# A change to a kernel

A Trainium2 kernel in raw Bass. Each change is traced through the code before it is run; then its result is given, and at the end why.

## The inputs

From the reference program:

~~~python
kernel_name = 'mk_xattn_ffn_d4_seqx_r8_9ba4a2'
~~~

The reference program's inputs, by name, type and shape:

~~~text
x: float32 [4, 256, 128]
ctx_768: float32 [4, 1601, 96]
mask_BxS_bf1: bool [4, 256]
mask_BxS2_bf1: bool [4, 1601]
mask_BxS_bk0: bool [4, 256]
L0_xattn_Wq: float32 [128, 128]
L0_xattn_Wk: float32 [96, 128]
L0_xattn_Wv: float32 [96, 128]
L0_xattn_W_film_in: float32 [128, 256]
L0_xattn_b_film_in: float32 [256]
L0_xattn_W_film_out: float32 [128, 256]
L0_xattn_b_film_out: float32 [256]
L0_xattn_g_norm_in: float32 [128]
L0_xattn_b_norm_in: float32 [128]
L0_xattn_g_norm_out: float32 [128]
L0_xattn_b_norm_out: float32 [128]
L0_xattn_g_ffn: float32 [128]
L0_xattn_b_ffn: float32 [128]
L0_xattn_W1: float32 [128, 512]
L0_xattn_b1: float32 [512]
L0_xattn_W2: float32 [512, 128]
L0_xattn_b2: float32 [128]
L0_xattn_log_dt: float32 [128]
L0_xattn_A_re: float32 [128, 64]
L0_xattn_A_im: float32 [128, 64]
L0_xattn_C_re: float32 [128, 64]
L0_xattn_C_im: float32 [128, 64]
L0_xattn_D_skip: float32 [128]
L0_xattn_mod_gate: float32 []
L0_ffn_Wq: float32 [128, 128]
L0_ffn_bq: float32 [128]
L0_ffn_Wk: float32 [128, 128]
L0_ffn_bk: float32 [128]
L0_ffn_Wv: float32 [128, 128]
L0_ffn_bv: float32 [128]
L0_ffn_Wo: float32 [128, 128]
L0_ffn_bo: float32 [128]
L0_ffn_router_w: float32 [128, 1]
L0_ffn_router_b: float32 [1]
L0_ffn_W1: float32 [4, 128, 512]
L0_ffn_b1: float32 [4, 512]
L0_ffn_W2: float32 [4, 512, 128]
L0_ffn_b2: float32 [4, 128]
L0_ffn_ln1_g: float32 [128]
L0_ffn_ln1_b: float32 [128]
L0_ffn_ln2_g: float32 [128]
L0_ffn_ln2_b: float32 [128]
L1_xattn_prompt: float32 [1, 64, 128]
L1_xattn_w_prompt: float32 [128, 96]
L1_xattn_w_img: float32 [128, 96]
L1_xattn_w_q: float32 [128, 512]
L1_xattn_w_k: float32 [96, 512]
L1_xattn_w_v: float32 [96, 512]
L1_xattn_w_out: float32 [512, 128]
L1_xattn_b_out: float32 [128]
L1_ffn_shared_w1: float32 [512, 128]
L1_ffn_shared_b1: float32 [512]
L1_ffn_shared_w2: float32 [128, 512]
L1_ffn_shared_b2: float32 [128]
L1_ffn_router_w: float32 [8, 128]
L1_ffn_router_b: float32 [8]
L1_ffn_spec_w1: float32 [8, 512, 128]
L1_ffn_spec_b1: float32 [8, 512]
L1_ffn_spec_w2: float32 [8, 128, 512]
L1_ffn_spec_b2: float32 [8, 128]
L2_xattn_Wq: float32 [128, 128]
L2_xattn_Wkv: float32 [256, 96]
L2_ffn_gate_w: float32 [128, 8]
L2_ffn_gate_b: float32 [8]
L2_ffn_w1: float32 [8, 128, 128]
L2_ffn_b1: float32 [8, 128]
L2_ffn_w2: float32 [8, 128, 128]
L2_ffn_b2: float32 [8, 128]
L2_ffn_w3: float32 [8, 128, 128]
L2_ffn_b3: float32 [8, 128]
L3_xattn_Wq: float32 [128, 128]
L3_xattn_Wk: float32 [128, 96]
L3_xattn_Wv: float32 [128, 96]
L3_xattn_Wo: float32 [128, 128]
L3_ffn_Wg: float32 [128, 8]
L3_ffn_Ws1: float32 [128, 256]
L3_ffn_Ws3: float32 [128, 256]
L3_ffn_Ws2: float32 [256, 128]
L3_ffn_We1: float32 [8, 128, 256]
L3_ffn_We3: float32 [8, 128, 256]
L3_ffn_We2: float32 [8, 256, 128]
~~~

## The kernel

This version passes the check below. Parts that the changes do not touch are left out, as marked.

~~~python
from contextlib import ExitStack
import concourse.bass as bass
from concourse import mybir
F32 = mybir.dt.float32
BF16 = mybir.dt.bfloat16
I32 = mybir.dt.int32
U32 = mybir.dt.uint32
ALU = mybir.AluOpType
ACT = mybir.ActivationFunctionType
AX = mybir.AxisListType
P = 128
B, T, D = 4, 256, 128
NT = T // P
S2, DC = 1601, 96
CT = (S2 + P - 1) // P
LAST = S2 - (CT - 1) * P
CH = 401
S2P = 4 * CH
EPS = 1e-5
TOPK, H0, DH0 = 32, 4, 32
# ... lines 21 to 25 left out
MARK = -3.0e38
# ... lines 27 to 49 left out
def build_in(nc, dram, ctx):
    def sb(name, shape, dt=F32):
        return ctx.enter_context(nc.sbuf_tensor(name, shape, dt))
    signal = {}
    def s(name):
        if name not in signal:
            signal[name] = ctx.enter_context(nc.semaphore(name))
        return signal[name]
    def lasting(name):
        return ctx.enter_context(nc.semaphore(name))
    weights_in = lasting("weights_in")
    setup_dve = lasting("setup_dve")
    setup_stage = lasting("setup_stage")
    setup_act = lasting("setup_act")
    setup_pe = lasting("setup_pe")
    kernel_out = lasting("kernel_out")
    kernel_in = lasting("kernel_in")
    pass_done = lasting("pass_done")
# ... lines 68 to 73 stand in the diff
    books = {"a": ([], {}), "b": ([], {})}
    now = ["a"]
    def put(pe, name, reader):
        order, number = books[now[0]]
        n = len(order)
        if n >= RING:
            before, count = order[n - RING]
            pe.wait_ge(s("ring_read_" + before), count)
        order.append((reader, 1 + sum(r == reader for r, _ in order)))
        number[name] = n
        return ring[:, n % RING, :]
    def full(e, name):
        number = books[now[0]][1]
        e.wait_ge(s("ring_full"), number[name] + 1)
        return ring[:, number[name] % RING, :]
    def made(e, name):
        order, number = books[now[0]]
        reader, count = order[number[name]]
        e.wait_ge(s("ring_read_" + reader), count)
    def filled(e, name):
        e.wait_ge(s("ring_full"), books[now[0]][1][name] + 1)
    resident = ["ident", "iota8", "sel", "sel2", "cF", "cG", "cols", "row1", "l0x_Wq", "l0x_Wk", "l0x_Wv",
# ... lines 96 to 98 left out
                "l3x_Wk", "l3x_Wv", "l3x_Wo", "l3f_gate"]
    w = {n: sb("w_" + n, list(dram[n].shape)) for n in resident}
# ... lines 101 to 107 stand in the diff
        r = ROW1[name]
        pick = w["ident"][0:len(ROW1), r:r + 1].to_broadcast([len(ROW1), rows])
# ... lines 110 to 116 left out
    X = sb("X", [P, NT, D])
    XN = sb("XN", [P, NT, D])
    XG = sb("XG", [P, NT, D])
    XNT = sb("XNT", [P, T])
    ctxT = sb("ctxT", [DC, N1])
# ... lines 122 to 127 left out
    XS = sb("XS", [P, B, NT, D])
    arena = sb("arena", [P, 17124])
    def carve(at, shape, dt=F32, rows=P):
        n = 1
        for k in shape:
            n *= k
        words = n if dt == F32 else (n + 1) // 2
        assert at + words <= 17124, (at, words)
        v = arena[0:rows, at:at + words]
        if dt != F32:
            v = v.bitcast(dt)[:, 0:n]
        if len(shape) == 2:
            v = v.rearrange("p (a b) -> p a b", a=shape[0])
        if len(shape) == 3:
            v = v.rearrange("p (a b c) -> p a b c", a=shape[0], b=shape[1])
        return v, at + words
    block = ctx.enter_context(nc.Block())
    def norm_vector(dve, u, src, dst=None):
        dst = XN if dst is None else dst
        for t in range(NT):
            dve.bn_stats(bn6[:, t, :], src[:, t, :]).then_inc(s("norm_stats"), 1)
        dve.wait_ge(s("norm_stats"), NT * (u + 1))
        for t in range(NT):
            dve.bn_aggr(mv[:, t, :], bn6[:, t, :]).then_inc(s("norm_var"), 1)
        dve.wait_ge(s("norm_var"), NT * (u + 1))
        dve.wait_ge(s("norm_rstd"), u + 1)
        for t in range(NT):
            dve.tensor_scalar(dst[:, t, :], src[:, t, :], mv[:, t, 0:1], rstd[:, t:t + 1],
                              ALU.subtract, ALU.mult).then_inc(s("normed"), 1)
# ... lines 157 to 161 left out
    def turn_tensor(pe, name, src, reader):
        bank = put(pe, name, reader)
        for t in range(NT):
            mm = pe.transpose(bank[:, t * P:(t + 1) * P], src[:, t, :], w["ident"][:])
        mm.then_inc(s("ring_full"), 1)
# ... lines 167 to 169 left out
    def norm_scalar(act, u, dst, affine=None):
        bank = full(act, ("norm", u))
        scale, bias = (col(affine[0]), col(affine[1])) if affine else (1.0, 0.0)
        act.activation(dst, bank[:, 0:T], ACT.Identity, scale=scale, bias=bias).then_inc(s("ring_read_act"), 1)
    def affine_vector(dve, u, g, b, dst, plus=None):
        dve.wait_ge(s("normed"), NT * (u + 1))
        G = rowb[:, ROWB[g], :].unsqueeze(1).to_broadcast([P, NT, D])
        Bb = rowb[:, ROWB[b], :].unsqueeze(1).to_broadcast([P, NT, D])
        dve.tensor_tensor(XG[:], XN[:], G, ALU.mult).then_inc(s("affine"), 1)
        n = affine_count[0] = affine_count[0] + 1
        dve.wait_ge(s("affine"), n)
        dve.tensor_tensor(dst, XG[:], Bb, ALU.add).then_inc(s("affine"), 1)
        n = affine_count[0] = affine_count[0] + 1
        dve.wait_ge(s("affine"), n)
        if plus is not None:
            dve.tensor_tensor(X[:], dst, plus, ALU.add).then_inc(s("affine"), 1)
            n = affine_count[0] = affine_count[0] + 1
            dve.wait_ge(s("affine"), n)
    affine_count = [0]
    at = 0
    s4_angle, at = carve(at, [16, P])
    s4_round, at = carve(at, [16, P])
    s4_V, at = carve(at, [16, P])
    s4_U, at = carve(at, [16, P])
    s4_amp, at = carve(at, [16, P])
# ... lines 195 to 198 left out
    for _n in scans:
        s4[_n], at = carve(at, [P])
    s4_K, _ = carve(at, [16, P], rows=16)
    KL = XG
    k_dram = nc.dram_tensor("scan_kernel", (16, 16, P), F32, kind="Internal").ap()
    def setup_sync(sp):
        for n in resident:
            sp.dma_start(w[n][:], dram[n]).then_inc(weights_in, 16)
        sp.dma_start(rowb[:], dram["rowb"].unsqueeze(0).to_broadcast([P, len(ROWB), P])).then_inc(weights_in, 16)
# ... lines 208 to 213 stand in the diff
        sp.dma_start(KL[:], k_dram.rearrange("(c a) b d -> (a b) c d", c=NT)).then_inc(kernel_in, 16)
    def setup_vector(dve):
# ... lines 216 to 224 left out
        dve.wait_ge(weights_in, 16 * n_weights)
# ... lines 226 to 233 left out
        add = lambda o, a, b: link(dve.tensor_tensor(o, a, b, ALU.add))
# ... lines 235 to 245 left out
        dve.sem_inc(setup_stage, 1)
# ... lines 247 to 272 left out
        def angles(step, shift):
# ... lines 274 to 277 left out
            dve.sem_inc(setup_stage, 1)
# ... lines 279 to 291 left out
        dve.sem_inc(setup_stage, 1)
        dve.wait_ge(setup_act, 6 + 17 + 17 + 1 + 4 + 2)
    def setup_scalar(act):
# ... lines 295 to 300 left out
        act.wait_ge(weights_in, 16 * n_weights)
# ... lines 302 to 309 left out
        link(act.activation(s4_round, s4_angle, ACT.Sin, scale=TURN))
# ... lines 311 to 313 left out
        link(act.activation(s4_round, s4_angle, ACT.Sin, scale=TURN))
# ... lines 315 to 317 left out
        link(act.activation(s4_round, s4_angle, ACT.Sin, scale=TURN))
# ... lines 319 to 325 left out
        act.activation(KF[:], acc[:].rearrange("p (a b) -> p a b", a=4), ACT.Copy).then_inc(setup_act, 1)
        act.wait_ge(setup_act, 6 + 17 + 17 + 1 + 4 + 2)
    def setup_tensor(pe):
        pe.wait_ge(weights_in, 16 * n_weights)
# ... lines 330 to 342 left out
    at = 0
    KT, at = carve(at, [S2P])
# ... lines 345 to 351 stand in the diff
    at = H0 * T + 3 * S2P
    CC, at = carve(at, [T], rows=DC)
    C0, at = carve(at, [T])
    XF, at = carve(at, [NT, D])
    Y, at = carve(at, [4, D])
    prod, at = carve(at, [4, 2 * D])
    YT, at = carve(at, [T])
    assert at <= H0 * T + 5 * S2P
    XT = sb("XT", [P, NT, D])
# ... lines 361 to 401 stand in the diff
            if n:
                pe.wait_ge(s("top_marked"), n)
                pe.wait_ge(s("l0x_exp"), n)
            for c in range(4):
                k = slice(c * CH, (c + 1) * CH)
                pe.matmul(wide[:, c, 0:CH], ones_bf[:], vmask_bf[:, k], start=True, stop=False)
# ... lines 408 to 436 stand in the diff
        pe.matmul(bank[:, 0:T], w["l0x_Wv"][:], CC, start=True, stop=True).then_inc(s("ring_full"), 1)
        made(pe, "l0x_c")
        for i, name in enumerate(("l0x_W_film_in", "l0x_W_film_out")):
            bank = put(pe, ("film", i), "act")
            for j in range(2):
                mm = pe.matmul(bank[:, j * T:(j + 1) * T], w[name][:, j * P:(j + 1) * P], C0, start=True, stop=True)
            mm.then_inc(s("ring_full"), 1)
# ... lines 444 to 446 left out
        bank = put(pe, "dft", "dve")
# ... lines 448 to 451 left out
        mm.then_inc(s("ring_full"), 1)
        pe.wait_ge(s("spectrum"), 4)
        bank = put(pe, "idft", "dve")
        for m in range(4):
            mm = pe.matmul(bank[:, 0:T], Y[:, m, :], w["cG"][:, m, :], start=m == 0, stop=m == 3)
        mm.then_inc(s("ring_full"), 1)
# ... lines 458 to 464 left out
    def turn_back(pe, name, src, reader):
        bank = put(pe, name, reader)
        for t in range(NT):
            mm = pe.transpose(bank[:, t * P:(t + 1) * P], src[:, t * P:(t + 1) * P], w["ident"][:])
        mm.then_inc(s("ring_full"), 1)
    def up_tensor(pe, name, W1, k=4):
        for i in range(2):
# ... lines 472 to 475 left out
            mm.then_inc(s("ring_full"), 1)
    def up_scalar(act, name, dst, func, bias):
        for i in range(2):
# ... lines 479 to 482 left out
            ins.then_inc(s("ring_read_act"), 1)
    def down_tensor(pe, name, bias, W2, k=4, src=None):
        src = H if src is None else src
        bank = put(pe, name, "dve")
        for t in range(NT):
            o = bank[:, t * P:(t + 1) * P]
            if bias:
                add_row(pe, o, bias, P)
# ... lines 491 to 513 stand in the diff
            if n:
                act.wait_ge(s("top_sum"), n)
            if n >= 2:
                act.wait_ge(s("top_rec"), n - 1)
            act.activation(top_e[:], top[:, n % 2, :], ACT.Exp, bias=neg_max[:, n % 2:n % 2 + 1],
                           accum_out=zsum[:, n % 2:n % 2 + 1]).then_inc(s("top_sum"), 1)
        def mean(t):
            for g0 in range(0, CT, 4):
                bank = full(act, ("l0x_mean", t, g0))
                k, n = (4, P) if g0 + 4 <= CT else (CT - g0, LAST)
                act.activation(AT[0:n, g0:g0 + k, :], bank[0:n, 0:k * P].rearrange("p (k n) -> p k n", k=k),
# ... lines 525 to 533 stand in the diff
        bank = full(act, "l0x_c")
        act.activation(C0, bank[:, 0:T], ACT.Copy).then_inc(s("ring_read_act"), 1)
        for i in range(2):
            bank = full(act, ("film", i))
            for j in range(2):
                ins = act.activation(FS[:, 2 * i + j, :], bank[:, j * T:(j + 1) * T], ACT.Identity,
                                     scale=col("gate"), bias=film_bias[:, 2 * i + j:2 * i + j + 1])
            ins.then_inc(s("ring_read_act"), 1)
        bank = full(act, "xf")
        act.activation(XF.rearrange("p t d -> p (t d)"), bank[:, 0:T], ACT.Copy).then_inc(s("ring_read_act"), 1)
        norm_scalar(act, 2, XNT[:], ("g_ffn", "b_ffn"))
        up_scalar(act, "l0x_h", H, ACT.Gelu, ("l0x_b1", 0))
# ... lines 546 to 572 stand in the diff
            ins.then_inc(s("top_step"), 1)
# ... lines 574 to 588 stand in the diff
            step(dve.max(best[:, 0:8], scores0))
            dve.tensor_scalar(neg_max[:, i:i + 1], best[:, 0:1], -1.0, None, ALU.mult).then_inc(s("top_neg"), 1)
            dve.match_replace(marked, best[:, 0:8], scores0, MARK).then_inc(s("top_marked"), 1)
            dve.wait_ge(s("top_marked"), n + 1)
            for r in range(1, TOPK // 8):
                if r == 2 and n:
                    recip(n - 1)
                step(dve.max(best[:, 8 * r:8 * r + 8], marked))
                ins = dve.match_replace(marked, best[:, 8 * r:8 * r + 8], marked, MARK)
# ... lines 598 to 604 stand in the diff
        dve.tensor_tensor(XNT1[:], XNT1[:], FS[:, 1, :], ALU.add).then_inc(s("filmed"), 1)
        bank = full(dve, "dft")
# ... lines 607 to 620 left out
        bank = full(dve, "idft")
# ... lines 622 to 626 left out
        bank = full(dve, "y_tm")
        flat = lambda v: v[:].rearrange("p t d -> p (t d)")
        dve.tensor_tensor(flat(X1), flat(XT), bank[:, 0:T], ALU.add).then_inc(s("ring_read_dve"), 1)
        made(dve, "y_tm")
        norm_vector(dve, 2, X1)
        bank = full(dve, "l0x_y")
# ... lines 633 to 639 stand in the diff
    QB, at = carve(at, [H16, T], BF16)
    VA, at = carve(at, [2 * CT, 4, 32])
    PT, at = carve(at, [3, 2 * T])
    qf, at = carve(at, [4, T])
    qr, at = carve(at, [4, T])
    q1, at = carve(at, [4, T], BF16)
    q2, at = carve(at, [4, T], BF16)
    q3, at = carve(at, [4, T], BF16)
    qa, at = carve(at, [4, T], BF16)
    qb, at = carve(at, [4, T], BF16)
    KR, at = carve(at, [2, CH])
# ... lines 651 to 687 left out
    def heads16_tensor(pe, a, N):
# ... lines 689 to 704 left out
        for step in steps:
            kind, g = step[0], step[1]
            if kind == "q":
# ... lines 708 to 710 left out
                mm.then_inc(s("ring_full"), 1)
            elif kind == "k":
                at, n = chunks[step[2]]
                bank = put(pe, (name,) + step, "dve")
                pe.matmul(bank[:, 0:n], a["Wk"][:, g, :], src[0:rows, at:at + n], start=True, stop=True).then_inc(s("ring_full"), 1)
            elif kind == "v":
# ... lines 717 to 723 left out
                mm.then_inc(s("ring_full"), 1)
# ... lines 725 to 737 left out
            elif kind == "n":
# ... lines 739 to 743 left out
                mm.then_inc(s("ring_full"), 1)
            elif kind == "s":
# ... lines 746 to 757 left out
                mm.then_inc(s("ring_full"), 1)
# ... lines 759 to 765 left out
            elif kind == "o":
# ... lines 767 to 770 left out
                mm.then_inc(s("ring_full"), 1)
        N["use"] += 1
        N["kr"] += 4 * len(chunks)
    def heads16_scalar(act, a, N):
# ... lines 775 to 777 left out
        for step in steps:
# ... lines 779 to 784 left out
            elif kind == "v":
# ... lines 786 to 793 left out
                ins.then_inc(s("ring_read_act"), 1)
            elif kind == "n":
                bank = full(act, (name,) + step)
                act.activation(nmT[:, g % 2, :], bank[0:8, 0:T], ACT.Copy).then_inc(s("ring_read_act"), 1)
            elif kind == "s":
# ... lines 799 to 803 left out
                act.activation(PT[0:r, N["s"] % 3, :], bank[0:r, :], ACT.Exp).then_inc(s("ring_read_act"), 1)
# ... lines 805 to 829 left out
                    ins = dve.tensor_scalar(qf[:, 2 * g + i, :], bank[:, i * T:(i + 1) * T], bias, a["scale"],
                                            ALU.add, ALU.mult)
# ... lines 832 to 927 left out
    FA = sb("FA", [P, NT, D])
# ... lines 929 to 988 left out
        bank = put(pe, "l0f_wo", "dve")
# ... lines 990 to 995 left out
        bank = put(pe, "l0f_key", "dve")
# ... lines 997 to 1004 left out
        bank = full(act, "l0f_aot")
# ... lines 1006 to 1017 left out
        bank = full(dve, "l0f_wo")
# ... lines 1019 to 1027 left out
        bank = full(dve, "l0f_key")
# ... lines 1029 to 1045 left out
    at = 0
    K1, at = carve(at, [2, N1])
    K1b, at = carve(at, [2, N1 + 1], BF16)
    V1, at = carve(at, [2 * CT1, 2, DH1 + 1])
    Q1m, at = carve(at, [H1, T])
    Q1b, at = carve(at, [H1, T], BF16)
    PT1, at = carve(at, [3, 2 * T])
    O1, at = carve(at, [NT, H1 * DH1])
    O1T, at = carve(at, [4, T])
# ... lines 1055 to 1076 left out
    def l1x_tensor(pe, N):
# ... lines 1078 to 1094 left out
        for step in plan8():
# ... lines 1096 to 1135 left out
            elif kind == "s":
# ... lines 1137 to 1143 left out
                pe.matmul(bank[0:r, :], K1[:, m % 2, k * P:k * P + r], Q1m[:, 2 * m:2 * m + 2, :],
                          start=False, stop=True).then_inc(s("ring_full"), 1)
# ... lines 1146 to 1152 left out
        for t in range(NT):
# ... lines 1154 to 1156 left out
            mm.then_inc(s("ring_full"), 1)
        made(pe, ("l1x_ot", 1))
        down_tensor(pe, "l1x_y", "b_out", w["l1x_w_out"], src=O1T)
    def l1x_scalar(act, N):
        norm_scalar(act, 7, XNT[:])
        n = 0
        for step in plan8():
# ... lines 1164 to 1167 left out
            if kind == "i":
                act.activation(ctxT[:, S2 + NPR:N1], bank[0:DC, 0:T], ACT.Copy).then_inc(s("ring_read_act"), 1)
            elif kind == "q":
                for i in range(2):
                    ins = act.activation(Q1m[:, 2 * m + i, :], bank[:, 0:T], ACT.Copy, scale=col("half", i))
                ins.then_inc(s("ring_read_act"), 1)
            elif kind == "k":
                a, k = chunks1[step[2]]
                act.activation(K1[:, m % 2, a:a + k], bank[:, 0:k], ACT.Copy).then_inc(s("ring_read_act"), 1)
            elif kind == "v":
# ... lines 1178 to 1181 left out
                ins.then_inc(s("ring_read_act"), 1)
            elif kind == "n":
                act.activation(nm1T[:, m % 2, :], bank[0:4, 0:T], ACT.Copy).then_inc(s("ring_read_act"), 1)
            elif kind == "s":
# ... lines 1186 to 1188 left out
                act.activation(PT1[0:r, n % 3, :], bank[0:r, :], ACT.Exp).then_inc(s("ring_read_act"), 1)
                n += 1
        for t in range(NT):
            bank = full(act, ("l1x_ot", t))
            act.activation(O1T[:, :, t * P:(t + 1) * P], bank.rearrange("p (m n) -> p m n", m=4), ACT.Copy).then_inc(s("ring_read_act"), 1)
    def l1x_gpsimd(pool, N):
# ... lines 1195 to 1197 left out
        for step in plan8():
# ... lines 1199 to 1202 left out
            elif kind == "n":
# ... lines 1204 to 1208 left out
                hi, whole = (v[:].rearrange("p (t j) -> p t j", t=NT) for v in (nm1_hi, nm1))
                pool.tensor_copy(nm1_2[:, :, 0:2], hi).then_inc(s("nm1"), 1)
                pool.tensor_tensor(nm1_2[:, :, 2:4], whole, hi, ALU.subtract).then_inc(s("nm1"), 1)
    def l1x_vector(dve, N):
        norm_vector(dve, 7, X)
        n_max = 0
        for step in plan8():
# ... lines 1216 to 1228 left out
            elif kind == "n":
                dve.wait_ge(s("max1"), n_max)
                dve.tensor_reduce(nm1[:], mx1[:, m % 2], AX.X, ALU.max, negate=True).then_inc(s("neg1"), 1)
            elif kind == "e":
                dve.wait_ge(s("pv1"), CT1 * (m + 1))
                sums = acc[:, 0:4 * (DH1 + 1)].rearrange("p (a d) -> p a d", a=4)
                dve.reciprocal(orec1[:], sums[:, :, DH1]).then_inc(s("orec1"), 1)
# ... lines 1236 to 1243 left out
        bank = full(dve, "l1x_y")
        flat = lambda v: v[:].rearrange("p t d -> p (t d)")
        dve.tensor_tensor(flat(X), flat(X), bank[:, 0:T], ALU.add).then_inc(s("ring_read_dve"), 1)
# ... lines 1247 to 1272 left out
    def logits_tensor(pe, name, W, bias_at, reader="dve"):
        bank = put(pe, name, reader)
# ... lines 1275 to 1279 left out
        mm.then_inc(s("ring_full"), 1)
# ... lines 1281 to 1293 left out
    def l1f_vector(dve, N):
        norm_vector(dve, 8, X)
        bank = full(dve, "l1f_lg")
# ... lines 1297 to 1304 left out
        link(dve.tensor_reduce(csum[:], comb[:, :, 1:9], AX.X, ALU.add))
        link(dve.reciprocal(crec[:], csum[:]))
# ... lines 1307 to 1309 left out
        experts_vector(dve, "l1f", N)
        dve.tensor_tensor(X[:], X[:], FA[:], ALU.add).then_inc(s("x_l1f"), 1)
# ... lines 1312 to 1321 stand in the diff
        made(pe, ("norm", 9))
        heads16_tensor(pe, L2X, N)
    def l2x_scalar(act, N):
        norm_scalar(act, 9, XNT[:])
        heads16_scalar(act, L2X, N)
# ... lines 1327 to 1336 stand in the diff
            dve.tensor_scalar(XN[:, t, :], XG[:, t, :], pmask[:, t:t + 1], None, ALU.mult).then_inc(s("masked"), 1)
        heads16_vector(dve, L2X, N)
        made(dve, ("l2x", "o", 3))
        dve.tensor_tensor(X[:], X[:], AO[:], ALU.add).then_inc(s("x_l2x"), 1)
        dve.wait_ge(s("x_l2x"), 1)
    at = 0
    HA, at = carve(at, [8, T])
    HB, at = carve(at, [8, T])
    YE, at = carve(at, [8, NT * D])
    GL, at = carve(at, [T], rows=8)
    GE, at = carve(at, [T], rows=8)
# ... lines 1348 to 1353 left out
    def l2f_tensor(pe, N):
        norm_tensor(pe, 10)
        made(pe, ("norm", 10))
        bank = put(pe, "l2f_lg", "act")
        pe.matmul(bank[0:8, 0:T], w["l2f_gate"][:], XNT[:], start=True, stop=True).then_inc(s("ring_full"), 1)
        for e in range(0, 8, 2):
# ... lines 1360 to 1362 left out
            mm.then_inc(s("ring_full"), 1)
        for e in range(0, 8, 2):
# ... lines 1365 to 1368 left out
            mm.then_inc(s("ring_full"), 1)
        for e in range(0, 8, 2):
# ... lines 1371 to 1377 left out
            mm.then_inc(s("ring_full"), 1)
        pe.wait_ge(s("l2f_gate"), 3)
        bank = put(pe, "l2f_p", "dve")
        for t in range(NT):
            mm = pe.transpose(bank[:, 8 * t:8 * t + 8], GE[:, t * P:(t + 1) * P], w["ident"][0:8, 0:8])
        mm.then_inc(s("ring_full"), 1)
        pe.wait_ge(s("l2f_w"), 1)
        bank = put(pe, "l2f_ind", "act")
        for t in range(NT):
            mm = pe.transpose(bank[0:8, t * P:(t + 1) * P], ind[:, t, :], w["ident"][:])
        mm.then_inc(s("ring_full"), 1)
# ... lines 1389 to 1393 left out
    def l2f_scalar(act, N, b):
        norm_scalar(act, 10, XNT[:])
        bank = full(act, "l2f_lg")
        act.activation(GL, bank[0:8, 0:T], ACT.Identity, bias=col("gate_b", 0, slice(0, 8))).then_inc(s("ring_read_act"), 1)
        act.wait_ge(s("l2f_gate"), 1)
        act.activation(GE, GL, ACT.Exp, bias=gm[:], accum_out=gs[:]).then_inc(s("l2f_exp"), 1)
        for layer, dst, bias in ((1, HA, "l2f_b1"), (2, HB, "l2f_b2")):
            for e in range(0, 8, 2):
# ... lines 1402 to 1404 left out
                ins.then_inc(s("ring_read_act"), 1)
        for e in range(0, 8, 2):
            bank = full(act, ("l2f_3", e))
            act.activation(YE[:, e:e + 2, :].rearrange("p e n -> p (e n)"), bank, ACT.Relu).then_inc(s("ring_read_act"), 1)
        bank = full(act, "l2f_ind")
        act.activation(INDT[:, bass.ds(b, 1), :].rearrange("p o t -> p (o t)"), bank[0:8, 0:T], ACT.Copy).then_inc(s("ring_read_act"), 1)
    def l2f_gpsimd(pool, N):
        norm_gpsimd(pool, 10)
    def l2f_vector(dve, N, b):
        norm_vector(dve, 10, X)
        made(dve, "l2f_lg")
        dve.tensor_reduce(gm[:], GL, AX.X, ALU.max, negate=True).then_inc(s("l2f_gate"), 1)
        dve.wait_ge(s("l2f_exp"), 1)
        dve.reciprocal(gr[:], gs[:]).then_inc(s("l2f_gate"), 1)
        dve.wait_ge(s("l2f_gate"), 2)
        dve.tensor_scalar(GE, GE, gr[:], None, ALU.mult).then_inc(s("l2f_gate"), 1)
        bank = full(dve, "l2f_p")
# ... lines 1422 to 1427 left out
        dve.tensor_copy(XS[:, bass.ds(b, 1)].rearrange("p o t d -> p (o t) d"), X[:]).then_inc(s("l2f_end"), 1)
        dve.wait_ge(s("l2f_end"), 2)
        made(dve, "l2f_ind")
    L3X = dict(name="l3x", nk=S2, rows=DC, src=ctxT, Wq=w["l3x_Wq"], Wk=w["l3x_Wk"], Wv=w["l3x_Wv"], bq=None, bk=None,
# ... lines 1432 to 1440 stand in the diff
        made(pe, "v8")
        bank = put(pe, "l2f_out", "dve")
        for t in range(NT):
            mm = pe.matmul(bank[:, t * P:(t + 1) * P], IT[:, t * P:(t + 1) * P], V8[:], start=True, stop=True)
# ... lines 1445 to 1451 stand in the diff
        made(pe, "l3x_aot")
        bank = put(pe, "l3x_wo", "dve")
        for t in range(NT):
            mm = pe.matmul(bank[:, t * P:(t + 1) * P], AOT[:, t * P:(t + 1) * P], w["l3x_Wo"][:], start=True, stop=True)
        mm.then_inc(s("ring_full"), 1)
    def l3_scalar(act, N, b):
        act.activation(IT[:], INDT[:, bass.ds(b, 1), :].rearrange("p o t -> p (o t)"), ACT.Copy).then_inc(s("indT"), 1)
        bank = full(act, "v8")
        act.activation(V8[:], bank[0:8, 0:P], ACT.Copy).then_inc(s("ring_read_act"), 1)
        norm_scalar(act, 0, XNT[:])
        heads16_scalar(act, L3X, N)
        bank = full(act, "l3x_aot")
        act.activation(AOT[:], bank[:, 0:T], ACT.Copy).then_inc(s("ring_read_act"), 1)
# ... lines 1465 to 1467 left out
    def l3_vector(dve, N, b):
        bank = full(dve, "l2f_out")
# ... lines 1470 to 1474 left out
        bank = full(dve, "l3x_wo")
        flat = lambda v: v[:].rearrange("p t d -> p (t d)")
        dve.tensor_tensor(flat(X), flat(X), bank[:, 0:T], ALU.add).then_inc(s("ring_read_dve"), 1)
        made(dve, "l3x_wo")
    G3 = sb("G3", [P, 2, 2, T])
    def l3f_tensor(pe, N):
# ... lines 1481 to 1484 left out
        def up(e):
            pe.wait_ge(s(f"expert_in{e % SLOTS}"), 16 * (e // SLOTS + 1))
            for part, reader in ((0, "act"), (1, "dve")):
# ... lines 1488 to 1491 left out
                mm.then_inc(s("ring_full"), 1)
# ... lines 1493 to 1501 left out
    def l3f_scalar(act, N):
        norm_scalar(act, 1, XNT[:])
        bank = full(act, "l3f_lg")
        act.activation(le[:].rearrange("p t d -> p (t d)"), bank[:, 0:16], ACT.Exp, scale=-1.0).then_inc(s("ring_read_act"), 1)
        for e in range(AFF["l3f"][1]):
            bank = full(act, ("l3f_up", e, 0))
            if e >= 2:
                made(act, ("l3f_up", e - 2, 1))
# ... lines 1510 to 1516 stand in the diff
        link(dve.tensor_scalar(le[:], le[:], 1.0, None, ALU.add))
        link(dve.reciprocal(lg[:], le[:]))
        best_two(dve, link)
        link(dve.tensor_tensor(comb[:, :, 1:9], lg[:], ind[:], ALU.mult))
        link(dve.tensor_reduce(csum[:], comb[:, :, 1:9], AX.X, ALU.add))
        link(dve.reciprocal(crec[:], csum[:]))
        for t in range(NT):
            link(dve.tensor_scalar(comb[:, t, 1:9], comb[:, t, 1:9], crec[:, t:t + 1], 1.0 / 3.0, ALU.mult, ALU.mult))
        link(dve.memset(comb[:, :, 0:1], 1.0 / 3.0))
        flat = lambda v: v.rearrange("p m t -> p (m t)")
        count = AFF["l3f"][1]
        def out(e):
            bank = full(dve, ("expert_y", e))
            if e:
                dve.wait_ge(s("summed"), N["sum"])
                made(dve, ("expert_y", e - 1))
            for t in range(NT):
                y, c = bank[:, t * P:(t + 1) * P], comb[:, t, e:e + 1]
                if e:
                    ins = dve.scalar_tensor_tensor(FA[:, t, :], y, c, FA[:, t, :], ALU.mult, ALU.add)
                else:
                    ins = dve.tensor_scalar(FA[:, t, :], y, c, None, ALU.mult)
                if t == 0:
                    ins.then_inc(s("summed"), 1)
                    N["sum"] += 1
            ins.then_inc(s("ring_read_dve"), 1)
        for e in range(count + 1):
            if e < count:
                bank = full(dve, ("l3f_up", e, 1))
                made(dve, ("l3f_up", e, 0))
                dve.tensor_tensor(flat(H2[:, e % 2, 0:2, :]), flat(G3[:, e % 2]), bank, ALU.mult).then_inc(s("ring_read_dve"), 1)
            if e:
# ... lines 1549 to 1555 stand in the diff
            e.wait_ge(pass_done, 5 * b)
            e.sem_inc(pass_cleared, 1)
            for sem in list(signal.values()):
                e.sem_clear(sem)
            e.sem_inc(pass_cleared, 1)
        e.wait_ge(pass_cleared, 2 * b)
        e.sem_inc(pass_left, 1)
    @block.tensor
    def _(pe):
        setup_tensor(pe)
# ... lines 1566 to 1572 stand in the diff
            l2x_tensor(pe, N)
            l2f_tensor(pe, N)
            leave(pe, b)
# ... lines 1576 to 1582 stand in the diff
    def _(sp):
# ... lines 1584 to 1609 stand in the diff
            l2x_scalar(act, N)
            l2f_scalar(act, N, b - 1)
            leave(act, b)
        now[0] = "b"
        with act.Fori(B + 1, 2 * B + 1) as b:
            N = counts()
            l3_scalar(act, N, b - (B + 1))
# ... lines 1617 to 1619 left out
    def _(pool):
# ... lines 1621 to 1631 left out
        with pool.Fori(B + 1, 2 * B + 1) as b:
# ... lines 1633 to 1637 left out
    def _(dve):
        setup_vector(dve)
# ... lines 1640 to 1657 stand in the diff
    f = np.arange(256)[None, :].astype(np.float64)
    ang = 2 * np.pi * t * f / 512
    fwd = np.concatenate([np.cos(ang), -np.sin(ang)], 1)
    fwd[:, 256] = np.cos(np.pi * t[:, 0])
    inv = np.concatenate([2 * np.cos(ang.T), -2 * np.sin(ang.T)], 0) / 512
    inv[0] = 1 / 512
    inv[256] = np.cos(np.pi * t[:, 0]) / 512
    cF = fwd.reshape(2, 128, 512).transpose(1, 0, 2)
    cG = inv.reshape(4, 128, 256).transpose(1, 0, 2)
    ident = np.eye(128)
# ... lines 1668 to 1722 left out
def _layout(np, w):
# ... lines 1724 to 1735 stand in the diff
        m["l0x_" + n] = c(w["L0_xattn_" + n])
    m["l0x_W2"] = c(w["L0_xattn_W2"].reshape(4, 128, 128).transpose(1, 0, 2))
    for n in ("A_re", "A_im", "C_re", "C_im"):
        m["l0x_" + n] = c(np.concatenate([w["L0_xattn_" + n].T] * 2, 0))
    m["l0x_log_dt"] = c(w["L0_xattn_log_dt"].reshape(1, 128))
# ... lines 1741 to 1745 left out
    both = lambda a, b: c(np.concatenate([a, b], -1))
    m["l0f_E"] = both(w["L0_ffn_W1"], w["L0_ffn_W2"].reshape(4, 4, 128, 128).transpose(0, 2, 1, 3).reshape(4, 128, 512))
# ... lines 1748 to 1777 left out
def kernel(**inputs):
# ... lines 1779 to 1783 left out
    dram = {k: nc.dram_tensor("in_" + k, a.shape, mybir.dt.from_np(a.dtype), kind="ExternalInput").ap()
            for k, a in arrays.items()}
    dram["out"] = nc.dram_tensor("out_x", (4, 2, 128, 128), F32, kind="ExternalOutput").ap()
# ... lines 1787 to 1789 left out
~~~

## The check

Each version is built for the chip and then run in the instruction-level simulator with its race detector on. The run must end, and the outputs must be finite and agree with the reference within bounds. A version can fail by a data race, a semaphore race, a deadlock, NaN or inf, wrong values, a read of memory that it has not written, or a refusal by the build. The simulator fills memory that was never written with NaN and refuses most reads of bytes that still belong to an earlier tile.

## Change 1, to the kernel above

~~~diff
--- before.py
+++ after.py
@@ -68,6 +68,9 @@
     pass_cleared = lasting("pass_cleared")
     pass_left = lasting("pass_left")
     out_stored = lasting("out_stored")
+    ctx_in = lasting("ctx_in")
+    ctx_tm_in = lasting("ctx_tm_in")
+    mask_in = lasting("mask_in")
     wide = ctx.enter_context(nc.psum_tensor("wide", [P, 4, 512], F32))
     ring = ctx.enter_context(nc.psum_tensor("ring", [P, RING, 512], F32))
     acc = ctx.enter_context(nc.psum_tensor("acc", [P, 512], F32))
@@ -101,7 +104,7 @@
     rowb = sb("rowb", [P, len(ROWB), P])
     cols, row1 = w["cols"], w["row1"]
     scans = ("l0x_A_re", "l0x_A_im", "l0x_C_re", "l0x_C_im", "l0x_log_dt")
-    n_weights = len(resident) + 1 + len(scans)
+    n_weights = len(resident) + 4 + len(scans)
     def col(name, i=0, rows=slice(0, P)):
         return cols[rows, COLS[name][0] + i:COLS[name][0] + i + 1]
     def add_row(pe, out, name, n, a=0, rows=P):
@@ -208,6 +211,12 @@
         for n in scans:
             src = dram[n] if n != "l0x_log_dt" else dram[n].to_broadcast([P, P])
             sp.dma_start(s4[n], src).then_inc(weights_in, 16)
+        sp.dma_start(XS[:], dram["x"]).then_inc(weights_in, 16)
+        sp.dma_start(tmask_int[:], dram["tmask"]).then_inc(weights_in, 16)
+        sp.dma_start(pmask_int[:], dram["pmask"]).then_inc(weights_in, 16)
+        context_in(sp, 0)
+        vision_mask_in(sp, 0)
+        context_tm_in(sp, 0)
         sp.wait_ge(setup_act, 6 + 17 + 17 + 1 + 4)
         sp.dma_start(k_dram, s4_K).then_inc(kernel_out, 16)
         sp.wait_ge(kernel_out, 16)
@@ -345,7 +354,7 @@
     QM, at = carve(at, [H0, T])
     W0, at = carve(at, [2, S2P])
     E0, at = carve(at, [2, S2P])
-    M0, at = carve(at, [H0, S2P])
+    A0, at = carve(at, [NT, S2P])
     AT, at = carve(at, [CT, P])
     at = H0 * T + S2P
     FS, at = carve(at, [4, T])
@@ -361,41 +370,42 @@
     ctx_tm = sb("ctx_tm", [P, CT, DC])
     vmask_int = sb("vmask_int", [1, S2], I32)
     vmask_bf = sb("vmask_bf", [1, S2P], BF16)
-    tmask_int = sb("tmask_int", [P, NT], I32)
+    tmask_int = sb("tmask_int", [P, B, NT], I32)
     tmask = sb("tmask", [P, NT])
+    pmask_int = sb("pmask_int", [P, B, NT], I32)
     top = sb("top", [P, 2, TOPK])
     top_e = sb("top_e", [P, TOPK])
     neg_max = sb("neg_max", [P, 2])
     zsum = sb("zsum", [P, 2])
     zrec = sb("zrec", [P, 2])
-    DG = sb("DG", [P, H0, P])
+    share = sb("share", [P, 2])
     XNT1 = sb("XNT1", [P, T])
     X1 = sb("X1", [P, NT, D])
     X2 = sb("X2", [P, NT, D])
     as4 = lambda v: v.rearrange("p (c n) -> p c n", c=4)
     scores0 = wide[:, :, 0:CH]
     n_top = NT * H0
-    def l0x_sync(sp, b):
-        sp.dma_start(X[:], dram["x"][bass.ds(b, 1)].rearrange("o p t d -> p (o t) d")).then_inc(s("x_in"), 16)
-        sp.dma_start(ctxT[:, 0:S2], dram["ctxT"][bass.ds(b, 1)].rearrange("o p n -> p (o n)")).then_inc(s("ctx_in"), 16)
-        sp.dma_start(vmask_int[:], dram["vmask"][bass.ds(b, 1)].rearrange("o p n -> p (o n)")).then_inc(s("mask_in"), 16)
-        sp.dma_start(tmask_int[:], dram["tmask"][bass.ds(b, 1)].rearrange("o p t -> p (o t)")).then_inc(s("mask_in"), 16)
+    def context_in(sp, b):
+        sp.dma_start(ctxT[:, 0:S2], dram["ctxT"][bass.ds(b, 1)].rearrange("o p n -> p (o n)")).then_inc(ctx_in, 16)
+    def vision_mask_in(sp, b):
+        sp.dma_start(vmask_int[:], dram["vmask"][bass.ds(b, 1)].rearrange("o p n -> p (o n)")).then_inc(mask_in, 16)
+    def context_tm_in(sp, b):
         whole = dram["ctx"][bass.ds(b, 1), 0:(CT - 1) * P, :].rearrange("o (c p) d -> p (o c) d", p=P)
-        sp.dma_start(ctx_tm[:, 0:CT - 1, :], whole).then_inc(s("ctx_tm_in"), 16)
+        sp.dma_start(ctx_tm[:, 0:CT - 1, :], whole).then_inc(ctx_tm_in, 16)
         rest = dram["ctx"][bass.ds(b, 1), (CT - 1) * P:S2, :].rearrange("o p d -> p (o d)")
-        sp.dma_start(ctx_tm[0:LAST, CT - 1, :], rest).then_inc(s("ctx_tm_in"), 16)
-    def l0x_tensor(pe, N):
+        sp.dma_start(ctx_tm[0:LAST, CT - 1, :], rest).then_inc(ctx_tm_in, 16)
+    def l0x_tensor(pe, N, b):
+        pe.wait_ge(ctx_in, 16 * b)
+        for c in range(4):
+            bank = put(pe, ("l0x_k", c), "act")
+            pe.matmul(bank[:, 0:CH], w["l0x_Wk"][:], ctxT[:, c * CH:(c + 1) * CH],
+                      start=True, stop=True).then_inc(s("ring_full"), 1)
         norm_tensor(pe, 0, XT)
         norm_tensor(pe, 1)
         made(pe, ("norm", 0))
         bank = put(pe, "l0x_q", "act")
         pe.matmul(bank[:, 0:T], w["l0x_Wq"][:], XNT[:], start=True, stop=True).then_inc(s("ring_full"), 1)
-        pe.wait_ge(s("ctx_in"), 16)
-        for c in range(4):
-            bank = put(pe, ("l0x_k", c), "act")
-            pe.matmul(bank[:, 0:CH], w["l0x_Wk"][:], ctxT[:, c * CH:(c + 1) * CH],
-                      start=True, stop=True).then_inc(s("ring_full"), 1)
-        made(pe, ("l0x_k", 3))
+        made(pe, "l0x_q")
         pe.wait_ge(s("vmask"), 1)
         def scores(t, h):
             n = t * H0 + h
@@ -408,29 +418,28 @@
                 mm = pe.matmul(wide[:, c, 0:CH], QM[:, h, t * P:(t + 1) * P], KT[:, k], start=False, stop=True)
             mm.then_inc(s("top_scores"), 1)
         def mean(t):
-            pe.wait_ge(s("diagonal"), H0 * (t + 1))
             if t:
+                pe.wait_ge(s("last_share"), 1)
                 pe.wait_ge(s("l0x_mixed"), t)
+            else:
+                pe.wait_ge(s("shared"), H0)
             for g0 in range(0, CT, 4):
                 bank = put(pe, ("l0x_mean", t, g0), "act")
                 for g in range(g0, min(g0 + 4, CT)):
                     n = tile_rows(g, S2)
-                    for h in range(H0):
-                        mm = pe.matmul(bank[0:n, (g - g0) * P:(g - g0 + 1) * P], M0[:, h, g * P:g * P + n],
-                                       DG[:, h, :], start=h == 0, stop=h == H0 - 1)
+                    mm = pe.transpose(bank[0:n, (g - g0) * P:(g - g0 + 1) * P], A0[:, t, g * P:g * P + n], w["ident"][:])
                 mm.then_inc(s("ring_full"), 1)
             made(pe, ("l0x_mean", t, 12))
-            pe.wait_ge(s("ctx_tm_in"), 32)
+            pe.wait_ge(ctx_tm_in, 32 * b)
             for g in range(CT):
                 n = tile_rows(g, S2)
                 mm = pe.matmul(acc[0:DC, t * P:(t + 1) * P], ctx_tm[0:n, g, :], AT[0:n, g, :],
                                start=g == 0, stop=g == CT - 1)
             mm.then_inc(s("l0x_mixed"), 1)
-        for t in range(NT):
-            for h in range(H0):
-                scores(t, h)
-                if (t, h) == (1, 0):
-                    mean(0)
+        for n in range(n_top):
+            scores(*divmod(n, H0))
+            if n == H0 + 2:
+                mean(0)
         mean(1)
         pe.wait_ge(s("l0x_cc"), 1)
         bank = put(pe, "l0x_c", "act")
@@ -491,23 +500,23 @@
             for m in range(k):
                 mm = pe.matmul(o, src[:, m, t * P:(t + 1) * P], W2[:, m, :], start=m == 0 and not bias, stop=m == k - 1)
         mm.then_inc(s("ring_full"), 1)
-    def l0x_scalar(act, N):
+    def l0x_scalar(act, N, b):
+        for c in range(4):
+            bank = full(act, ("l0x_k", c))
+            act.activation(KT[:, c * CH:(c + 1) * CH], bank[:, 0:CH], ACT.Copy).then_inc(s("ring_read_act"), 1)
         norm_scalar(act, 0, XNT[:])
         norm_scalar(act, 1, XNT1[:], ("g_norm_in", "b_norm_in"))
-        act.wait_ge(s("mask_in"), 32)
+        act.wait_ge(mask_in, 16 * b)
         act.activation(vmask_bf[:, 0:S2], vmask_int[:], ACT.Copy, scale=MASKED, bias=-MASKED).then_inc(s("vmask"), 1)
         bank = full(act, "l0x_q")
         for h in range(H0):
             ins = act.activation(QM[:, h, :], bank[:, 0:T], ACT.Copy, scale=col("head4", h))
         ins.then_inc(s("ring_read_act"), 1)
-        for c in range(4):
-            bank = full(act, ("l0x_k", c))
-            act.activation(KT[:, c * CH:(c + 1) * CH], bank[:, 0:CH], ACT.Copy).then_inc(s("ring_read_act"), 1)
         def exps(n):
             act.wait_ge(s("top_neg"), n + 1)
             act.wait_ge(s("top_marked"), n + 1)
             if n >= 2:
-                act.wait_ge(s("kept"), n - 1)
+                act.wait_ge(s("shared"), n - 1)
             act.activation(as4(E0[:, n % 2, :]), scores0, ACT.Exp, bias=neg_max[:, n % 2:n % 2 + 1]).then_inc(s("l0x_exp"), 1)
         def sums(n):
             act.wait_ge(s("top_done"), n + 1)
@@ -525,9 +534,14 @@
                                ACT.Copy).then_inc(s("ring_read_act"), 1)
         for n in range(n_top):
             exps(n)
+            if n:
+                act.wait_ge(s("kept"), n)
+                act.wait_ge(s("top_rec"), n)
+                i = (n - 1) % 2
+                act.activation(E0[:, i, :], E0[:, i, :], ACT.Copy, scale=share[:, i:i + 1]).then_inc(s("scaled"), 1)
+            if n == H0 + 1:
+                mean(0)
             sums(n)
-            if n == H0:
-                mean(0)
         mean(1)
         act.wait_ge(s("l0x_mixed"), 2)
         act.activation(CC, acc[0:DC, 0:T], ACT.Copy).then_inc(s("l0x_cc"), 1)
@@ -546,27 +560,28 @@
     def l0x_gpsimd(pool, N):
         norm_gpsimd(pool, 0)
         norm_gpsimd(pool, 1)
-        for n in range(n_top):
+        for n in range(n_top - 1):
             t, h = divmod(n, H0)
-            if n == H0:
-                pool.wait_ge(s("l0x_mixed"), 1)
             pool.wait_ge(s("top_done"), n + 1)
-            pool.tensor_scalar(M0[:, h, :], W0[:, n % 2, :], MARK, None, ALU.is_equal).then_inc(s("kept_mask"), 1)
+            pool.wait_ge(s("l0x_exp"), n + 1)
+            i = n % 2
+            pool.tensor_scalar(W0[:, i, :], W0[:, i, :], MARK, None, ALU.is_equal).then_inc(s("kept_mask"), 1)
             pool.wait_ge(s("kept_mask"), n + 1)
-            pool.wait_ge(s("l0x_exp"), n + 1)
-            pool.tensor_tensor(M0[:, h, :], M0[:, h, :], E0[:, n % 2, :], ALU.mult).then_inc(s("kept"), 1)
-            pool.wait_ge(s("top_rec"), n + 1)
-            pool.tensor_scalar(DG[:, h, :], w["ident"][:], zrec[:, n % 2:n % 2 + 1], tmask[:, t:t + 1],
-                               ALU.mult, ALU.mult).then_inc(s("diagonal"), 1)
+            pool.tensor_tensor(E0[:, i, :], W0[:, i, :], E0[:, i, :], ALU.mult).then_inc(s("kept"), 1)
+            pool.wait_ge(s("scaled"), n + 1)
+            if h:
+                pool.tensor_tensor(A0[:, t, :], A0[:, t, :], E0[:, i, :], ALU.add).then_inc(s("shared"), 1)
+            else:
+                pool.tensor_copy(A0[:, t, :], E0[:, i, :]).then_inc(s("shared"), 1)
+            pool.wait_ge(s("shared"), n + 1)
         norm_gpsimd(pool, 2)
         norm_gpsimd(pool, 3)
-    def l0x_vector(dve, N):
-        dve.wait_ge(s("x_in"), 16)
-        norm_vector(dve, 0, X, XT)
+    def l0x_vector(dve, N, b):
+        x = XS[:, bass.ds(b - 1, 1)].rearrange("p o t d -> p (o t) d")
+        norm_vector(dve, 0, x, XT)
         dve.wait_ge(s("normed"), NT)
         norm_vector(dve, 1, XT)
-        dve.wait_ge(s("mask_in"), 32)
-        dve.tensor_scalar(tmask[:], tmask_int[:], 1.0 / H0, None, ALU.mult).then_inc(s("tmask"), 1)
+        dve.tensor_scalar(tmask[:], tmask_int[:, bass.ds(b - 1, 1)].rearrange("p o t -> p (o t)"), 1.0 / H0, None, ALU.mult).then_inc(s("tmask"), 1)
         steps = [0]
         def step(ins):
             steps[0] += 1
@@ -574,15 +589,18 @@
             dve.wait_ge(s("top_step"), steps[0])
         def recip(n):
             dve.wait_ge(s("top_sum"), n + 1)
+            dve.reciprocal(zrec[:, n % 2:n % 2 + 1], zsum[:, n % 2:n % 2 + 1]).then_inc(s("top_z"), 1)
+            dve.wait_ge(s("top_z"), n + 1)
             if n >= 2:
-                dve.wait_ge(s("diagonal"), n - 1)
-            dve.reciprocal(zrec[:, n % 2:n % 2 + 1], zsum[:, n % 2:n % 2 + 1]).then_inc(s("top_rec"), 1)
+                dve.wait_ge(s("scaled"), n - 1)
+            dve.tensor_tensor(share[:, n % 2:n % 2 + 1], zrec[:, n % 2:n % 2 + 1], tmask[:, n // H0:n // H0 + 1],
+                              ALU.mult).then_inc(s("top_rec"), 1)
         dve.wait_ge(s("tmask"), 1)
         for n in range(n_top):
             i = n % 2
             best, marked = top[:, i, :], as4(W0[:, i, :])
             if n >= 2:
-                dve.wait_ge(s("kept_mask"), n - 1)
+                dve.wait_ge(s("kept"), n - 1)
                 dve.wait_ge(s("top_sum"), n - 1)
                 dve.wait_ge(s("l0x_exp"), n - 1)
             dve.wait_ge(s("top_scores"), n + 1)
@@ -598,7 +616,16 @@
                 if r < TOPK // 8 - 1:
                     step(ins)
             ins.then_inc(s("top_done"), 1)
+        dve.wait_ge(s("top_done"), n_top)
+        dve.wait_ge(s("l0x_exp"), n_top)
+        last = E0[:, (n_top - 1) % 2, :]
+        dve.scalar_tensor_tensor(last, W0[:, (n_top - 1) % 2, :], MARK, last, ALU.is_equal, ALU.mult).then_inc(s("last_kept"), 1)
         recip(n_top - 1)
+        dve.wait_ge(s("last_kept"), 1)
+        dve.wait_ge(s("top_rec"), n_top)
+        dve.wait_ge(s("shared"), n_top - 1)
+        dve.scalar_tensor_tensor(A0[:, 1, :], last, share[:, (n_top - 1) % 2:(n_top - 1) % 2 + 1], A0[:, 1, :],
+                                 ALU.mult, ALU.add).then_inc(s("last_share"), 1)
         made(dve, ("film", 1))
         dve.tensor_tensor(XNT1[:], XNT1[:], FS[:, 0, :], ALU.mult).then_inc(s("filmed"), 1)
         dve.wait_ge(s("filmed"), 1)
@@ -633,7 +660,7 @@
         dve.tensor_tensor(flat(X2), flat(X1), bank[:, 0:T], ALU.add).then_inc(s("ring_read_dve"), 1)
         made(dve, "l0x_y")
         norm_vector(dve, 3, X2)
-        affine_vector(dve, 3, "g_norm_out", "b_norm_out", XG[:], X[:])
+        affine_vector(dve, 3, "g_norm_out", "b_norm_out", XG[:], x)
     at = 0
     KS, at = carve(at, [3, 1602], BF16)
     QA, at = carve(at, [H16, T], BF16)
@@ -1312,10 +1339,7 @@
         dve.wait_ge(s("x_l1f"), 1)
     L2X = dict(name="l2x", nk=S2, rows=DC, src=ctxT, Wq=w["l2x_Wq"], Wk=w["l2x_Wk"], Wv=w["l2x_Wv"], bq=None, bk=None,
                bv=None, scale=float(DH16) ** -0.5, after=("masked", 2), last_o=("l0f", "o", 3), last_n=("l0f", "n", 3))
-    pmask_int = sb("pmask_int", [P, NT], I32)
     pmask = sb("pmask", [P, NT])
-    def l2x_sync(sp, b):
-        sp.dma_start(pmask_int[:], dram["pmask"][bass.ds(b, 1)].rearrange("o p t -> p (o t)")).then_inc(s("pmask_in"), 16)
     def l2x_tensor(pe, N):
         pe.wait_ge(s("masked"), 2)
         turn_tensor(pe, ("norm", 9), XN, "act")
@@ -1327,10 +1351,9 @@
     def l2x_gpsimd(pool, N):
         norm_gpsimd(pool, 9)
         heads16_gpsimd(pool, L2X, N)
-    def l2x_vector(dve, N):
+    def l2x_vector(dve, N, b):
         norm_vector(dve, 9, X, XG)
-        dve.wait_ge(s("pmask_in"), 16)
-        dve.tensor_copy(pmask[:], pmask_int[:]).then_inc(s("pmask"), 1)
+        dve.tensor_copy(pmask[:], pmask_int[:, bass.ds(b, 1)].rearrange("p o t -> p (o t)")).then_inc(s("pmask"), 1)
         dve.wait_ge(s("pmask"), 1)
         dve.wait_ge(s("normed"), NT * 10)
         for t in range(NT):
@@ -1432,9 +1455,7 @@
                bv=None, scale=float(DH16) ** -0.5, after=None, last_o=None, last_n=None)
     V8 = sb("V8", [8, D])
     IT = sb("IT", [8, T])
-    def l3_sync(sp, b):
-        sp.dma_start(ctxT[:, 0:S2], dram["ctxT"][bass.ds(b, 1)].rearrange("o p n -> p (o n)")).then_inc(s("ctx_in"), 16)
-    def l3_tensor(pe, N):
+    def l3_tensor(pe, N, b):
         bank = put(pe, "v8", "act")
         pe.transpose(bank[0:8, 0:P], VACC[:], w["ident"][:]).then_inc(s("ring_full"), 1)
         pe.wait_ge(s("indT"), 1)
@@ -1445,7 +1466,7 @@
         mm.then_inc(s("ring_full"), 1)
         norm_tensor(pe, 0)
         made(pe, ("norm", 0))
-        pe.wait_ge(s("ctx_in"), 16)
+        pe.wait_ge(ctx_in, 16 * b)
         heads16_tensor(pe, L3X, N)
         made(pe, ("l3x", "o", 3))
         turn_tensor(pe, "l3x_aot", AO, "act")
@@ -1510,7 +1531,7 @@
             act.activation(G3[:, e % 2].rearrange("p m t -> p (m t)"), bank, ACT.Silu).then_inc(s("ring_read_act"), 1)
     def l3f_gpsimd(pool, N):
         norm_gpsimd(pool, 1)
-    def l3f_vector(dve, N):
+    def l3f_vector(dve, N, b):
         norm_vector(dve, 1, X)
         made(dve, "l3f_lg")
         link = chain(dve, "l3f_route")
@@ -1549,7 +1570,8 @@
                 out(e - 1)
         dve.wait_ge(s("summed"), N["sum"])
         made(dve, ("expert_y", count - 1))
-        dve.tensor_tensor(X[:], X[:], FA[:], ALU.add).then_inc(s("x_out"), 1)
+        dve.wait_ge(out_stored, 16 * (b - B))
+        dve.tensor_tensor(XG[:], X[:], FA[:], ALU.add).then_inc(s("x_out"), 1)
     def leave(e, b, clears=False):
         e.sem_inc(pass_done, 1)
         if clears:
@@ -1566,7 +1588,7 @@
         now[0] = "a"
         with pe.Fori(1, B + 1) as b:
             N = counts()
-            l0x_tensor(pe, N)
+            l0x_tensor(pe, N, b)
             l0f_tensor(pe, N)
             l1x_tensor(pe, N)
             l1f_tensor(pe, N)
@@ -1576,7 +1598,7 @@
         now[0] = "b"
         with pe.Fori(B + 1, 2 * B + 1) as b:
             N = counts()
-            l3_tensor(pe, N)
+            l3_tensor(pe, N, b)
             l3f_tensor(pe, N)
             leave(pe, b)
     @block.sync
@@ -1584,26 +1606,37 @@
         setup_sync(sp)
         now[0] = "a"
         with sp.Fori(1, B + 1) as b:
-            l0x_sync(sp, b - 1)
-            l2x_sync(sp, b - 1)
             experts_sync(sp, "l0f")
+            sp.wait_ge(s("vmask"), 1)
+            vision_mask_in(sp, b)
+            sp.wait_ge(s("l0x_mixed"), NT)
+            context_tm_in(sp, b)
             experts_sync(sp, "l1f")
+            filled(sp, ("l2x", "k", 3, 3))
+            filled(sp, ("l2x", "v", 3))
+            context_in(sp, b)
             leave(sp, b)
+        sp.sem_inc(out_stored, 16)
         now[0] = "b"
         with sp.Fori(B + 1, 2 * B + 1) as b:
-            l3_sync(sp, b - (B + 1))
             experts_sync(sp, "l3f")
+            filled(sp, ("l3x", "k", 3, 3))
+            filled(sp, ("l3x", "v", 3))
+            context_in(sp, b - B)
             sp.wait_ge(s("x_out"), 1)
-            sp.dma_start(dram["out"][bass.ds(b - (B + 1), 1)].rearrange("o t p d -> p (o t) d"), X[:]).then_inc(s("out_done"), 16)
-            sp.wait_ge(s("out_done"), 16)
+            sp.dma_start(dram["out"][bass.ds(b - (B + 1), 1)].rearrange("o t p d -> p (o t) d"), XG[:]).then_inc(out_stored, 16)
             leave(sp, b)
+        sp.wait_ge(out_stored, 16 * (B + 1))
+        sp.wait_ge(ctx_in, 16 * (2 * B + 1))
+        sp.wait_ge(ctx_tm_in, 32 * (B + 1))
+        sp.wait_ge(mask_in, 16 * (B + 1))
     @block.scalar
     def _(act):
         setup_scalar(act)
         now[0] = "a"
         with act.Fori(1, B + 1) as b:
             N = counts()
-            l0x_scalar(act, N)
+            l0x_scalar(act, N, b)
             l0f_scalar(act, N)
             l1x_scalar(act, N)
             l1f_scalar(act, N)
@@ -1640,18 +1673,18 @@
         now[0] = "a"
         with dve.Fori(1, B + 1) as b:
             N = counts()
-            l0x_vector(dve, N)
+            l0x_vector(dve, N, b)
             l0f_vector(dve, N)
             l1x_vector(dve, N)
             l1f_vector(dve, N)
-            l2x_vector(dve, N)
+            l2x_vector(dve, N, b - 1)
             l2f_vector(dve, N, b - 1)
             leave(dve, b, clears=True)
         now[0] = "b"
         with dve.Fori(B + 1, 2 * B + 1) as b:
             N = counts()
             l3_vector(dve, N, b - (B + 1))
-            l3f_vector(dve, N)
+            l3f_vector(dve, N, b)
             leave(dve, b, clears=True)
 def _constants(np):
     t = np.arange(256)[:, None].astype(np.float64)
@@ -1724,12 +1757,13 @@
     c = lambda a: np.ascontiguousarray(a)
     ft = lambda a: c(a.reshape(a.shape[:-2] + (-1, 128, a.shape[-1])))
     m = {}
-    m["x"] = c(w["x"].reshape(4, 2, 128, 128).transpose(0, 2, 1, 3))
-    ctx = w["ctx_768"]
+    m["x"] = c(w["x"].reshape(4, 2, 128, 128).transpose(2, 0, 1, 3))
+    again = lambda a: c(np.concatenate([a, a[0:1]], 0))
+    ctx = again(w["ctx_768"])
     m["ctxT"] = c(ctx.transpose(0, 2, 1))
     m["ctx"] = c(ctx)
-    m["vmask"] = w["mask_BxS2_bf1"].astype(np.int32).reshape(4, 1, 1601)
-    tok = lambda a: c(a.astype(np.int32).reshape(4, 2, 128).transpose(0, 2, 1))
+    m["vmask"] = again(w["mask_BxS2_bf1"].astype(np.int32).reshape(4, 1, 1601))
+    tok = lambda a: c(a.astype(np.int32).reshape(4, 2, 128).transpose(2, 0, 1))
     m["tmask"] = tok(w["mask_BxS_bf1"])
     m["pmask"] = tok(w["mask_BxS_bk0"])
     for n in ("Wq", "Wk", "Wv", "W_film_in", "W_film_out", "W1"):
~~~

### Trace

1. Hunks in order.
   - Three lasting semaphores are added: `ctx_in`, `ctx_tm_in`, `mask_in`.
   - `n_weights` gains 3.
   - `setup_sync` loads `XS`, `tmask_int`, `pmask_int` and the first context, mask and `ctx_tm`.
   - The arena replaces `M0` [4,1604] with `A0` [2,1604], so `AT` moves down. `DG` goes and `share` comes.
   - PE, ACT: the K matmuls and copies come first; `mean` uses transposes of `A0`; `mean(0)` moves.
   - ACT scales `E0`. Pool masks and sums into `A0` for seven heads. DVE does the eighth.
   - The l0x input and residual are a slice of `XS`.
   - `pmask` reads a slice. PE l3 waits `ctx_in`.
   - The output goes through `XG` with `out_stored`.
   - SP prefetches for the next pass. The host layouts of x, masks and contexts change.

2. Weight count. The `weights_in` DMAs are the residents, `rowb`, 5 scans and 3 new ones. `len(resident) + 4 + len(scans)` equals that sum. The context, mask and `ctx_tm` DMAs use their own semaphores.

3. Host shapes. x goes (4,2,128,128) to (128,4,2,128), which matches `XS` [P,B,NT,D]. `tok` goes (4,2,128) to (128,4,2), which matches [P,B,NT]. `again` makes five rows, so index 4 is legal and holds batch 0.

4. `ctx_in` counts. Setup gives 16. Pass 1 waits 16; after it row 1 loads, and pass 2 waits 32. Pass 4 loads row 4, a copy of batch 0, giving 80. Phase b at b=5 waits 80 and has batch 0. It then loads row 1, so b=6 waits 96. After b=8 the value is 144, equal to `16 * (2 * B + 1)`. Each load is issued only after the previous value was waited for, so no two loads fill one count. `ctx_tm_in` ends at 32*5 and `mask_in` at 16*5, as the final waits say.

5. Can a prefetch overwrite data still being read? `vision_mask_in` follows `vmask` >= 1, the completion of the only reader. `context_tm_in` follows `l0x_mixed` >= 2, the end of the last `ctx_tm` matmul. `context_in` follows `filled` for `("l2x","k",3,3)` and `("l2x","v",3)`. Matmuls complete in program order, so all earlier reads of `ctxT` are finished. The `k` key form follows from `(name,) + step`; the `v` step's form is in left-out lines. ACT's write in l1x touches columns from `S2+NPR`, disjoint from 0:S2. SP blocks in `experts_sync(sp, "l1f")` before the two `filled` waits, but no engine needs the prefetches in the same pass.

6. K first. PE puts k0..k3, norm 0, norm 1, q; ACT reads k0..k3, norm 0, norm 1, vmask, q. The orders agree. `made(pe, "l0x_q")` comes after all ACT reads before it, so KT and QM are both complete before the scores.

7. First pass: KT lies at arena words 0..1603, over `s4_angle`. ACT leaves setup only after `setup_act` reaches its full count, which includes KF, made from `acc` after the kernel round trip. The s4 users are therefore done. PE itself now starts K without going through DVE's norm. It reads `ctxT` columns 1601..1603, whose first writer is in left-out lines, and may reuse a ring bank used in setup, also left out. No printed line shows a conflict.

8. Arena. KT 1604, QM to 2628, W0 to 5836, E0 to 9044, A0 to 12252, AT to 13916. FS starts at 2628 over W0; CC through YT lie in 5836..9044 over E0. Are W0 and E0 free then? CC follows `l0x_mixed` >= 2, which follows `last_share`, which follows the last reads of W0 and E0. They are free.

9. Head pipeline, n=0. DVE marks, ACT does exps(0), DVE ends rounds, ACT sums(0), Pool masks W0 and then E0, giving kept=1.
   n=1: exps(1). DVE in round 2 runs `recip(0)`, which needs top_sum 1, available from sums(0). top_rec=1, ACT scales E0 slot 0, scaled=1. Pool copies it to A0, shared=1. Then sums(1).
   n=2: exps(2) needs shared 1. DVE's write of W0 slot 0 needs kept 1. Both cover head 0.
   n=5: exps(5) needs shared 4, which covers head 3 in slot 1. ACT scales head 4, then enters `mean(0)`.

10. Does `mean(0)` deadlock, with ACT at n=5 and PE after scores(6)? scores(6) needs top_marked 6 and l0x_exp 6. exps(5) is issued before ACT blocks, and DVE marks head 5 without sums(5): its gates are kept 4, top_sum 4, l0x_exp 4 and top_scores 6. PE goes on, with shared 4 already on its way from scaled 4. ACT drains four banks, then sums(5) has its top_done 6, because recip(4) needs only top_sum 5. exps(6) finds scores(6) done. The cycle never closes.

11. Last head. ACT at n=7: exps(7) needs shared 6, then it scales head 6 (scaled 7) and runs sums(7). Pool's seventh trip reaches shared 7. DVE waits top_done 8 and l0x_exp 8, masks `last`, and runs `recip(7)` with top_sum 8 and scaled 6. It then waits last_kept, top_rec 8 and shared 7 before adding to A0[:,1]. PE's mean(1) waits `last_share`. These are elementwise SBUF operations starting at partition 0.

12. Small buffers. `zrec` is rewritten at n while `share` of n-2 read it. The reciprocal waits top_sum n+1; sums(n) was issued after ACT waited top_rec >= n, so that read is complete. `share` is rewritten after `scaled` n-1. `zsum` is gated by top_rec n-1, now later than the reciprocal. `neg_max` and `top` keep their gates.

13. Mean arithmetic. The old sum over heads of M0*ident*zrec*tmask equals the transpose of the sum of kept*E0*share, with share = zrec*tmask. The transpose takes [128,n] to [n,128]; the last group has n=65, and ACT reads 65 rows. AT is rewritten for t=1 only after PE waited `l0x_mixed` >= 1. In `acc` the second group clears only written bits, and the first group's data stays.

14. `XS`. Pass b reads slot b-1, and `l2f_vector` overwrites slot b-1 at the end of that pass, on DVE, after its residual use. Phase b reads the overwritten slots. The final affine writes X from `x`, and X has no earlier reader in l0x. The `pmask` index is b-1 through the caller.

15. Output. SP adds 16 once; b=5 waits 16, b=6 waits 32, b=8 waits 64, and the final wait is 80. XG is rewritten only after the earlier store landed, and X is free for the next pass. `x_out` is cleared only after SP has waited on it and left. The Trainium skill's DMA page says a DMA semaphore must be 0 at first DMA use, and here it is 16. The counts and order stay exact, but a strict checker could object. Whether `l3_vector` uses XG is in left-out lines.

16. Forecast: no certain fault found. The riskiest new access is DVE's A0[:,1] update beside Pool's adds, closed by `dve.wait_ge(s("shared"), n_top - 1)`. What remains is PE's early start after setup and the preloaded `out_stored`. The version is expected to pass.

Verdict before the run: it passes the check (chance of passing: 77 in 100).

### Result

The version passed the check.

## Why change 1 passed

A near version failed with a semaphore race:

~~~text
SemaphoreRace: The program ends on core 0 but no engine of the core is ordered after these semaphore increments. Wait for each on core 0 before the program ends (a plain Pool drain also waits for Pool's own DMAs):
  semaphore $112 ctx_tm_in: SP (I-4508) (incremented it to 160)
  semaphore $113 mask_in: SP (I-4497) (incremented it to 80)
~~~

From that version to this one:

~~~diff
--- before.py
+++ after.py
@@ -1629,4 +1629,6 @@
         sp.wait_ge(out_stored, 16 * (B + 1))
         sp.wait_ge(ctx_in, 16 * (2 * B + 1))
+        sp.wait_ge(ctx_tm_in, 32 * (B + 1))
+        sp.wait_ge(mask_in, 16 * (B + 1))
     @block.scalar
     def _(act):
~~~

The easiest place to break is the end of the program. SP now prefetches for the next pass: `vision_mask_in(sp, b)` and `context_tm_in(sp, b)` run in passes 1 to 4 on top of the load in `setup_sync`. That makes five mask loads (16*5 = 80) and five `ctx_tm` loads of two DMAs each (32*5 = 160).

The consumers wait `pe.wait_ge(ctx_tm_in, 32 * b)` and `act.wait_ge(mask_in, 16 * b)` with b at most 4, so they reach only 128 and 64. The last loads, of the copied row 4, have no reader. Without further waits, no engine is ordered after the increments to 160 and 80.

The near version lacked exactly `sp.wait_ge(ctx_tm_in, 32 * (B + 1))` and `sp.wait_ge(mask_in, 16 * (B + 1))`. Its message names those two semaphores, at 160 and 80. It does not name `ctx_in` or `out_stored`, whose closing waits (144 and 80) it already had.

The rule comes from the message: some engine of the core must be ordered after each DMA's increment before the program ends. The DMA page adds that only the full count shows that the data has landed.

Inside the passes, the prefetches are held behind their last readers by `sp.wait_ge(s("vmask"), 1)`, `sp.wait_ge(s("l0x_mixed"), NT)` and the two `filled` waits on the `l2x` steps, or in phase b on the `l3x` steps. What a chip does with the unread loads in flight at the end was not run.

The trace in hindsight. Step 4 decided it: its totals 144, 32*5 and 16*5 match the closing waits, and two of them match the message. It did not say that the last mask and `ctx_tm` loads have no consumer, so that those waits are required; step 16 ranked another access as riskiest.



Steps 5, 7 and 15 rested partly on left-out lines: the `v` step's form, the writer of `ctxT` columns 1601..1603 and the ring banks used in setup, and `l3_vector`'s use of XG. The pass settles these for the simulator. It also shows that the checker accepts `out_stored` starting at 16. It does not settle the DMA page's advice that a DMA semaphore be 0 at first DMA use on a chip.

To carry over. When loads are moved one pass ahead, count the DMAs against the highest value that any consumer waits for, and check that a wait before the program ends covers the last prefetch, which nobody reads.
